# A change to a kernel

A Trainium2 kernel in raw Bass. Each change is traced through the code before it is run; then its result is given, and at the end why.

## The inputs

The reference program's inputs, by name, type and shape:

~~~text
x: float32 [16, 128, 128]
ctx_1024: float32 [16, 128, 128]
L0_xattn_Wq: float32 [128, 128]
L0_xattn_bq: float32 [128]
L0_xattn_Wk: float32 [128, 128]
L0_xattn_bk: float32 [128]
L0_xattn_Wv: float32 [128, 128]
L0_xattn_bv: float32 [128]
L0_xattn_Wo: float32 [128, 128]
L0_xattn_bo: float32 [128]
L0_ffn_router_w: float32 [128, 8]
L0_ffn_router_b: float32 [8]
L0_ffn_w1: float32 [8, 128, 1024]
L0_ffn_b1: float32 [8, 1024]
L0_ffn_w2: float32 [8, 512, 128]
L0_ffn_b2: float32 [8, 128]
~~~

## The kernel

This version passes the check below. Parts that the changes do not touch are left out, as marked.

~~~python
import concourse.bass as bass
from concourse import mybir
from contextlib import ExitStack
B = 16
S = 128
D = 128
HEADS = 16
HD = D // HEADS
E = 8
F = 512
PAIRS = B // 2
TOKENS = B * S
TILES = TOKENS // S + E - 1
TOKEN_COL, EXPERT_COL = 2 * D, 2 * D + 1
WIDTH = 2 * D + 2
NO_TOKEN = 2 * TOKENS
FIRST = 4
PARTS = 3
SLOTS = 6
ROWS = SLOTS * HD
DEPTH = 64
HALF = HEADS // 2
EPS = 1e-5
def xattn_ffn(nc, x, ctx_in, columns, row_vectors, w1, b1, w2, b2, out):
    f32, bf16, f16 = mybir.dt.float32, mybir.dt.bfloat16, mybir.dt.float16
    i32, u32 = mybir.dt.int32, mybir.dt.uint32
    ALU = mybir.AluOpType
    ACT = mybir.ActivationFunctionType
    X = mybir.AxisListType.X
    qk_dram = nc.dram_tensor("qk_stacked", (PAIRS, 2, ROWS, 2, HALF, 2 * S), bf16).ap()
    tiles_dram = nc.dram_tensor("tile_rows", (TILES * S, WIDTH), f32).ap()
    with ExitStack() as stack:
        def sb(name, shape, dt=f32):
            return stack.enter_context(nc.sbuf_tensor(name, shape, dt))
        def sem(name):
            return stack.enter_context(nc.semaphore(name))
        ident = sb("ident", [128, 128])
        ident_bf = sb("ident_bf", [128, 128], bf16)
# ... lines 39 to 42 left out
        number = sb("number", [128, E])
        token_no = sb("token_no", [128, 2], i32)
        empty = sb("empty", [128, WIDTH])
        eps = sb("eps", [128, 1])
        power = sb("power", [128, B])
        columns_sb = sb("columns_sb", [128, 4 * D + E + 3])
        wq_sb, wk_sb, wv_sb, wo_sb = (columns_sb[:, k * D:(k + 1) * D] for k in range(4))
# ... lines 50 to 73 left out
        rowmax = [sb(f"rowmax{u}", [128, HEADS]) for u in range(2)]
        maxres = [sb(f"maxres{u}", [128, HEADS]) for u in range(2)]
        maxparts = [sb(f"maxparts{u}", [128, 2, 8, HALF], bf16) for u in range(2)]
        maxT = [sb(f"maxT{u}", [128, S], bf16) for u in range(2)]
# ... lines 78 to 80 left out
        rsum = sb("rsum", [128, HEADS])
        att = sb("att", [128, HEADS, HD])
        attT = sb("attT", [128, S])
        rows = sb("rows", [128, 4, WIDTH])
        stats2 = sb("stats2", [128, 6])
        mv2 = [sb(f"mv2{u}", [128, 2]) for u in range(2)]
        var2 = [sb(f"var2{u}", [128, 1]) for u in range(2)]
        rstd2 = [sb(f"rstd2{u}", [128, 1]) for u in range(2)]
        x2T = sb("x2T", [128, S])
        logits = sb("logits", [128, 2, E])
        top = sb("top", [128, 2, 8])
        topi = sb("topi", [128, 2, 8], u32)
        onehot = sb("onehot", [128, 2, E], bf16)
        seen = sb("seen", [128, E], bf16)
        filled = sb("filled", [128, E])
        current = sb("current", [128, E])
        another = sb("another", [128, E])
        origin = sb("origin", [128, E])
        handed_out = sb("handed_out", [128, 1])
        counts = sb("counts", [128, 3 * E])
        short = sb("short", [128, E])
        one_more = sb("one_more", [128, E])
        current_now = sb("current_now", [128, E])
        jump = sb("jump", [128, E])
        added = [sb(f"added{k}", [128, 4 + E]) for k in range(4)]
        grown = sb("grown", [128, E])
        in_new = sb("in_new", [128, 2, E])
        place = sb("place", [128, 2, E])
        placef = sb("placef", [128, 2])
        zero = sb("zero", [128, 2], u32)
        placei = sb("placei", [128, 2], u32)
        place_at = sb("place_at", [128, 2], u32)
        numbers = [sb(f"numbers{q}", [128, 1], u32) for q in range(4)]
        expert = [sb(f"expert{q}", [1, 1], u32) for q in range(4)]
# ... lines 115 to 123 left out
        bank = [stack.enter_context(nc.psum_tensor(f"bank{n}", [128, 512], f32)) for n in range(8)]
# ... lines 125 to 134 left out
        a_mm, max_ok, maxparts_ok, maxT_mm, maxT_ok = (
            sem(n) for n in ("a_mm", "max_ok", "maxparts_ok", "maxT_mm", "maxT_ok"))
        b_mm, probs_ok, vpad_ok, pv_mm, oT_ok, o_mm, att_ok, attT_mm, attT_ok, wo_mm = (
            sem(n) for n in ("b_mm", "probs_ok", "vpad_ok", "pv_mm", "oT_ok", "o_mm", "att_ok",
                             "attT_mm", "attT_ok", "wo_mm"))
        x2_var, x2_rstd, x2n_ok, x2T_mm, x2T_ok, lg_mm, lg_read = (
            sem(n) for n in ("x2_var", "x2_rstd", "x2n_ok", "x2T_mm", "x2T_ok", "lg_mm", "lg_read"))
        onehot_ok, rank_mm, rank_read, counts_ok, jump_ok, routed, wo_read = (
            sem(n) for n in ("onehot_ok", "rank_mm", "rank_read", "counts_ok", "jump_ok", "routed", "wo_read"))
        tiles_empty = sem("tiles_empty")
        placed = [sem("placed0"), sem("placed1")]
        loaded = [sem(f"loaded{q}") for q in range(4)]
# ... lines 147 to 151 left out
        N_IN_FFN = 3 * E + 1
        def wait(eng, s, value):
            if isinstance(value, int) and value <= 0:
                return
            eng.wait_ge(s, value)
        def run_front(eng, ahead, step, depth=1, before_last=lambda: None):
            for k in range(depth):
                ahead(k, k % 2)
            for k in range(2):
                ahead(k + depth, (k + depth) % 2)
                step(k, k % 2, 0)
            with eng.Fori(1, PAIRS // 2 - 1) as i:
                for u in range(2):
                    ahead(2 * i + u + depth, (u + depth) % 2)
                    step(2 * i + u, u, i)
            for k in range(PAIRS - 2, PAIRS):
                if k + depth < PAIRS:
                    ahead(k + depth, (k + depth) % 2)
                if k == PAIRS - 1:
                    before_last()
                step(k, k % 2, k // 2)
        def slot(slot_fn, b):
            slot_fn(b, b // 2, b % 2, b // 2 % 2, 0 <= b < B, b + 1 < B, 1 <= b <= B, 2 <= b <= B + 1,
                    b % 2 == 0 and b >= 4)
        def run_slots(eng, slot_fn):
            for b in range(4):
                slot(slot_fn, b)
            with eng.Fori(1, B // 4 - 1) as i:
                for k in range(4):
                    slot_fn(4 * i + k, 2 * i + k // 2, k % 2, k // 2, True, True, True, True, k % 2 == 0)
            for b in range(B - 4, B + 3):
                slot(slot_fn, b)
        def run_tiles(eng, step_fn):
            def peeled(j):
                step_fn(j, j // 4, j % 4, lambda k: 0 <= j + k < TILES)
            for j in range(4):
                peeled(j)
            with eng.Fori(1, (TILES - 3) // 4) as i:
                for q in range(4):
                    step_fn(4 * i + q, i, q, lambda k: True)
            for j in range(4 * ((TILES - 3) // 4), TILES + 2):
                peeled(j)
# ... lines 194 to 198 left out
            def write_parts(pair, u):
                sp.wait_ge(parts_ok, 2 * pair + 2)
                dst = qk_dram[bass.ds(pair, 1), :, :, :, :, :].rearrange(
                    "o q (r d) p i t -> (d p i) (o q r) t", r=SLOTS)
                sp.dma_start(dst, parts[u][:, :, :]).then_inc(qk_out[u], 16)
            def load_qk(pair, c):
                for h in range(2):
                    src = qk_dram[bass.ds(pair, 1), :, :, h, :, :].rearrange("o q k i t -> k (o q) (i t)")
                    dst = qk[c][64 * h:64 * h + ROWS, :, :, :].rearrange("k q i t -> k q (i t)")
                    sp.dma_start(dst, src).then_inc(qk_in, 16)
            def load_expert(e):
                sp.dma_start(w1_sb[:, bass.ds(e * (2 * F), 2 * F)],
                             w1[bass.ds(e, 1), :, :].rearrange("o p f -> (o p) f")).then_inc(in_ffn, 16)
                sp.dma_start(w2_sb[:, bass.ds(e * F, F)].rearrange("p (c d) -> p c d", d=D),
                             w2[bass.ds(e, 1), :, :].rearrange("o (c p) d -> p (o c) d", p=128)
                             ).then_inc(in_ffn, 16)
                sp.dma_start(b1_sb[:, bass.ds(e * (2 * F), 2 * F)],
                             b1[bass.ds(e, 1), :].rearrange("o f -> (o f)").partition_broadcast(128)
                             ).then_inc(in_ffn, 16)
# ... lines 218 to 232 left out
            def slot_fn(b, p, u, c, now, nxt, prev, prev2, route):
                if now and u == 0 and not (isinstance(p, int) and p in (0, PAIRS - 1)):
                    sp.wait_ge(qk_in, 32 * (p + 1))
                    wait(sp, b_mm, 4 * b)
                    load_qk(p + 1, 1 - c)
                if now and u == 1:
                    load_expert(p)
                if isinstance(b, int) and b == B - 1:
                    sp.dma_start(b2_sb[:, :], b2.partition_broadcast(128)).then_inc(in_ffn, 16)
            run_slots(sp, slot_fn)
            def load_tile(j, q):
                sp.dma_start(got[q][:, :], tiles_dram[bass.ds(j * S, S), :]).then_inc(loaded[q], 16)
# ... lines 245 to 248 left out
            def step_fn(j, i, q, has):
                if has(3):
                    wait(sp, gotT_mm, j)
                    wait(sp, base_ok, j)
                    load_tile(j + 3, (q + 3) % 4)
            run_tiles(sp, step_fn)
        @block.gpsimd
        def _(pool):
# ... lines 257 to 291 left out
            for h in range(2):
                for a in range(PARTS):
# ... lines 294 to 297 left out
                    pool.drain()
            g.tensor_copy(ident_bf[:, :], ident[:, :]).then_inc(consts, 1)
            with pool.Fori(0, PAIRS // 2) as i:
                for u in range(2):
                    pair = 2 * i + u
                    pool.wait_ge(high_ok, pair + 1)
                    g.tensor_tensor(resid[u][:, :, :], qkf[u][:, :, :], parts[u][:, 0::SLOTS, :],
                                    ALU.subtract).then_inc(resid_ok, 1)
            pool.wait_ge(obias_ready, 1)
            pool.wait_ge(v_ok, PAIRS)
            def hand_out(p):
                pool.wait_ge(counts_ok, p - 1)
                g.tensor_tensor(short[:, :], counts[:, 2 * E:3 * E], filled[:, :], ALU.subtract)
                g.tensor_copy(current_now[:, :], current[:, :])
                pool.drain()
                g.tensor_scalar(one_more[:, :], short[:, :], 0.0, float(S), ALU.is_gt, ALU.mult)
                g.tensor_scalar(another[:, :], short[:, :], float(S), float(S), ALU.is_gt, ALU.mult)
                pool.drain()
                g.tensor_tensor(added[0][:, 4:], one_more[:, :], another[:, :], ALU.add)
                g.tensor_scalar(grown[:, :], short[:, :], 0.0, None, ALU.is_gt)
                pool.drain()
                g.tensor_tensor(added[1][:, 4:], added[0][:, 4:], added[0][:, 3:3 + E], ALU.add)
                g.tensor_tensor(filled[:, :], filled[:, :], added[0][:, 4:], ALU.add)
                pool.drain()
                g.tensor_tensor(added[2][:, 4:], added[1][:, 4:], added[1][:, 2:2 + E], ALU.add)
                g.tensor_tensor(origin[:, :], filled[:, :], current[:, :], ALU.add)
                pool.drain()
                g.tensor_tensor(added[3][:, 4:], added[2][:, 4:], added[2][:, 0:E], ALU.add)
                g.tensor_scalar(origin[:, :], origin[:, :], handed_out[:, 0:1], None, ALU.subtract)
                pool.drain()
                g.tensor_tensor(jump[:, :], added[3][:, 4:], origin[:, :], ALU.subtract).then_inc(jump_ok, 1)
                g.tensor_tensor(handed_out[:, :], handed_out[:, :], added[3][:, 3 + E:4 + E], ALU.add)
                pool.drain()
                g.tensor_tensor(grown[:, :], grown[:, :], jump[:, :], ALU.mult)
                pool.drain()
                g.tensor_tensor(current[:, :], current[:, :], grown[:, :], ALU.add)
            def scatter_rows(q, c):
                pool.wait_ge(routed, q + 1)
                g.tensor_tensor(place_at[:, :], placei[:, :], zero[:, :], ALU.add)
                pool.drain()
                for k in range(2):
                    g.indirect_dma_start(tiles_dram[:, :], bass.IndirectOffsetOnAxis(place_at[:, k:k + 1], 0),
                                         rows[:, 2 * c + k, :], None).then_inc(placed[k], 16)
            def slot_fn(b, p, u, c, now, nxt, prev, prev2, route):
                if nxt:
                    wait(pool, pv_mm, 4 * b)
                    g.tensor_copy(vpad[1 - u][:, :, 0:HD],
                                  v_all[:, bass.ds(b + 1, 1), :].rearrange("k o (h c) -> k (o h) c", h=HEADS)
                                  ).then_inc(vpad_ok, 1)
                if now:
                    xb = xb_all[:, bass.ds(b, 1), :].rearrange("t o d -> t (o d)")
                    g.tensor_tensor(xb, xb, obias[:, :], ALU.add).then_inc(xb_ready, 1)
                if route:
                    hand_out(p)
                if prev:
                    w = 1 - u
                    row = rows[:, 2 * c if u else 2 * (1 - c) + 1, :]
                    pool.wait_ge(x2_var, b)
                    g.tensor_tensor(var2[w][:, :], mv2[w][:, 1:2], eps[:, :], ALU.add)
                    pool.drain()
                    g.tensor_tensor(rstd2[w][:, :], var2[w][:, :], power[:, 0:1], ALU.pow)
                    pool.drain()
                    g.tensor_scalar(row[:, D:2 * D], row[:, 0:D], mv2[w][:, 0:1], rstd2[w][:, 0:1],
                                    ALU.subtract, ALU.mult).then_inc(x2n_ok, 1)
                if route:
                    scatter_rows(p - 2, c)
            slot(slot_fn, -1)
# ... lines 365 to 367 left out
            def note_expert(j, i, q, used):
                pool.wait_ge(loaded[q], 16 * (i + 1))
                wait(pool, y_mm, used)
                g.tensor_tensor(expert[q][:, :], got[q][0:1, EXPERT_COL:WIDTH].bitcast(u32), zero[0:1, 0:1],
                                ALU.add).then_inc(expert_ok, 1)
            note_expert(0, 0, 0, 0)
            def step_fn(j, i, q, has):
                if has(1):
                    note_expert(j + 1, i + (q + 1) // 4, (q + 1) % 4, j - 2)
                if has(0):
# ... lines 378 to 384 left out
                    g.tensor_tensor(base[q][:, :], got[q][:, 0:D], b2_sb[:, bass.ds(e * D, D)],
                                    ALU.add).then_inc(base_ok, 1)
                elif has(-2):
                    pool.wait_ge(final_ok, j - 1)
# ... lines 389 to 397 left out
        def _(act):
# ... lines 399 to 403 left out
            def evac_T(pair, u):
                act.wait_ge(T_mm, pair + 1)
                wait(act, V_mm, pair - 1)
                a.copy(stagedT[u][:, :], bank[u][:, :]).then_inc(T_ok, 1)
            def evac_P(pair, u, half):
                act.wait_ge(P_mm, pair + 1)
                wait(act, resid_ok, pair - 1)
                a.activation(qkf[u][:, 0, :], bank[2 + u][:, 0:2 * S], ACT.Identity, bias=bq_sb[:, 0:1])
                a.activation(qkf[u][:, 1, :], bank[2 + u][:, 2 * S:4 * S], ACT.Identity,
                             bias=bk_sb[:, 0:1]).then_inc(qkf_ok, 1)
                act.wait_ge(qkf_ok, pair + 1)
                wait(act, qk_out[u], 16 * half)
                a.copy(parts[u][:, 0::SLOTS, :], qkf[u][:, :, :]).then_inc(high_ok, 1)
                act.wait_ge(V_mm, pair + 1)
                a.copy(v_all[:, bass.ds(2 * pair, 2), :].rearrange("k b d -> k (b d)"),
                       bank[4 + u][:, 0:2 * D]).then_inc(v_ok, 1)
            def slot_fn(b, p, u, c, now, nxt, prev, prev2, route):
                def exps(f):
                    act.wait_ge(b_mm, 4 * b + f + 1)
                    wait(act, pv_mm, 4 * b + f - 3)
                    a.activation(probsT[f][:, :], bank[2 + f % 2][:, :], ACT.Exp,
                                 scale=float(HD) ** -0.5).then_inc(probs_ok, 1)
                if now:
                    for f in range(4):
                        exps(f)
                if prev2:
                    act.wait_ge(x2T_mm, b - 1)
                    wait(act, lg_mm, b - 2)
                    a.copy(x2T[:, :], bank[7][:, 0:S]).then_inc(x2T_ok, 1)
                if prev:
                    act.wait_ge(attT_mm, b)
                    wait(act, wo_mm, b - 1)
                    a.copy(attT[:, :], bank[6][:, 0:S]).then_inc(attT_ok, 1)
                if nxt:
                    act.wait_ge(maxT_mm, b + 2)
                    a.copy(maxT[1 - u][:, :], bank[6][:, 0:S // 2].bitcast(bf16)).then_inc(maxT_ok, 1)
                if now:
                    act.wait_ge(pv_mm, 4 * b + 4)
                    wait(act, o_mm, b)
                    a.copy(oT[:, :], bank[4][:, :]).then_inc(oT_ok, 1)
            run_front(act, evac_T, evac_P, before_last=lambda: slot(slot_fn, -1))
            run_slots(act, slot_fn)
            def step_fn(j, i, q, has):
                u = q % 2
                if has(1):
                    act.wait_ge(gotT_mm, j + 2)
                    wait(act, h_mm, j)
                    a.copy(gotT[1 - u][:, :], bank[6][:, 0:S]).then_inc(gotT_ok, 1)
                if has(0):
                    act.wait_ge(gate_ok, j + 1)
                    wait(act, hid_ok, j - 1)
                    a.activation(sig[u][:, :], gate[u][:, :], ACT.Sigmoid).then_inc(sig_ok, 1)
                if has(-1):
                    act.wait_ge(hidT_mm, j)
                    wait(act, y_mm, j - 2)
                    a.copy(hidT[1 - u][:, :], bank[5 - u][:, :]).then_inc(hidT_ok, 1)
            act.wait_ge(gotT_mm, 1)
            a.copy(gotT[0][:, :], bank[6][:, 0:S]).then_inc(gotT_ok, 1)
            run_tiles(act, step_fn)
        @block.vector
        def _(dve):
# ... lines 465 to 478 left out
            def stage(pair, u):
                wait(dve, T_mm, pair - 1)
                if isinstance(pair, int) and 2 * pair == FIRST:
                    dve.wait_ge(x_rstd, 2)
                for k in range(2):
                    b = bass.ds(2 * pair + k, 1)
                    v.tensor_scalar(staged[u][:, k, :], x_all[:, b, :].rearrange("t o d -> t (o d)"),
                                    mv1[:, b, 0:1].rearrange("t o d -> t (o d)"), rstd1[:, b],
                                    ALU.subtract, ALU.mult)
                v.tensor_copy(staged[u][:, 2:4, :], ctx_all[:, bass.ds(2 * pair, 2), :]).then_inc(staged_ok, 1)
            def split(pair, u, half):
                s = parts[u]
                dve.wait_ge(high_ok, pair + 1)
                dve.wait_ge(resid_ok, pair + 1)
                v.tensor_copy(s[:, 1::SLOTS, :], resid[u][:, :, :])
                v.tensor_copy(s[:, 3:5, :], s[:, 0:1, :].to_broadcast([128, 2, 2 * S]))
                v.tensor_copy(s[:, 8:12:3, :], s[:, 6:7, :].to_broadcast([128, 2, 2 * S]))
                dve.drain()
                v.tensor_tensor(s[:, 2:11:8, :], resid[u][:, :, :], s[:, 1::SLOTS, :], ALU.subtract
                                ).then_inc(parts_ok, 1)
                v.tensor_copy(s[:, 5:10:4, :], s[:, 1::SLOTS, :]).then_inc(parts_ok, 1)
            def slot_fn(b, p, u, c, now, nxt, prev, prev2, route):
                w = 1 - u
                def maxes(f):
                    dve.wait_ge(a_mm, 4 * b + f + 5)
                    v.tensor_reduce(rowmax[w][:, 4 * f:4 * f + 4],
                                    bank[f % 2][:, :].rearrange("t (j k) -> t j k", j=4), X, ALU.max
                                    ).then_inc(max_ok, 1)
                def take_ranks():
                    dve.wait_ge(rank_mm, p - 1)
                    v.tensor_copy(counts[:, :], bank[6][:, 0:3 * E]).then_inc(rank_read, 1)
                    dve.drain()
                    v.tensor_tensor(in_new[:, :, :], counts[:, 0:2 * E].rearrange("t (k e) -> t k e", k=2),
                                    filled[:, :].unsqueeze(1).to_broadcast([128, 2, E]), ALU.is_ge
                                    ).then_inc(counts_ok, 1)
                if nxt:
                    for f in range(4):
                        maxes(f)
                        if f == 1 and route:
                            take_ranks()
                if route and not nxt:
                    take_ranks()
                mp = maxparts[w]
                top_in = rowmax[w][:, :].rearrange("t (p i) -> t p i", p=2)
                res = maxres[w][:, :].rearrange("t (p i) -> t p i", p=2)
                o = bank[5][:, :].rearrange("t (h c) -> t h c", c=32)
                dve.drain()
                if nxt:
                    v.tensor_copy(mp[:, :, 0, :], top_in)
                if prev:
                    dve.wait_ge(o_mm, b)
                    v.reciprocal(rsum[:, :], o[:, :, HD])
                dve.drain()
                if nxt:
                    v.tensor_tensor(res, top_in, mp[:, :, 0, :], ALU.subtract)
                if prev:
                    wait(dve, attT_mm, b - 1)
                    v.tensor_tensor(att[:, :, :], o[:, :, 0:HD],
                                    rsum[:, :].unsqueeze(2).to_broadcast([128, HEADS, HD]),
                                    ALU.mult).then_inc(att_ok, 1)
                if nxt:
                    dve.drain()
                    v.tensor_copy(mp[:, :, 1, :], res)
                    dve.drain()
                    v.tensor_tensor(mp[:, :, 2, :], res, mp[:, :, 1, :], ALU.subtract).then_inc(maxparts_ok, 1)
                if prev:
                    if u == 1:
                        wait(dve, placed[0], 16 * (p - 1))
                        wait(dve, placed[1], 16 * (p - 1))
                    last_row = rows[:, 2 * c if u else 2 * (1 - c) + 1, :]
                    dve.wait_ge(wo_mm, b)
                    dve.wait_ge(xb_ready, b)
                    v.tensor_tensor(last_row[:, 0:D], bank[7][:, 0:D],
                                    xb_all[:, bass.ds(b - 1, 1), :].rearrange("t o d -> t (o d)"), ALU.add
                                    ).then_inc(wo_read, 1)
                    dve.drain()
                    v.bn_stats(stats2[:, :], last_row[:, 0:D])
                    dve.drain()
                    v.bn_aggr(mv2[w][:, :], stats2[:, :]).then_inc(x2_var, 1)
                if prev2:
                    dve.wait_ge(lg_mm, b - 1)
                    v.tensor_tensor(logits[:, u, :], bank[5][:, 0:E], rb_sb[:, :], ALU.add).then_inc(lg_read, 1)
                    if u == 1:
                        dve.drain()
                        for k in range(2):
                            v.max(top[:, k, :], logits[:, k, :])
                        dve.drain()
                        for k in range(2):
                            v.max_index(topi[:, k, :], top[:, k, :], logits[:, k, :])
                        dve.drain()
                        v.tensor_tensor(onehot[:, :, :], number[:, :].unsqueeze(1).to_broadcast([128, 2, E]),
                                        topi[:, :, 0:1].to_broadcast([128, 2, E]), ALU.is_equal
                                        ).then_inc(onehot_ok, 1)
                if route:
                    ranks = counts[:, 0:2 * E].rearrange("t (k e) -> t k e", k=2)
                    over_pair = lambda a: a[:, :].unsqueeze(1).to_broadcast([128, 2, E])
                    meta = rows[:, 2 * c:2 * c + 2, :]
                    v.tensor_tensor(seen[:, :], seen[:, :], onehot[:, 0, :], ALU.add)
                    v.tensor_copy(meta[:, :, TOKEN_COL:EXPERT_COL].bitcast(u32), token_no[:, :].unsqueeze(2))
                    v.tensor_copy(meta[:, :, EXPERT_COL:WIDTH].bitcast(u32), topi[:, :, 0:1])
                    dve.wait_ge(jump_ok, p - 1)
                    v.tensor_tensor(place[:, :, :], ranks, over_pair(current_now), ALU.add)
                    dve.drain()
                    v.tensor_tensor(in_new[:, :, :], in_new[:, :, :], over_pair(jump), ALU.mult)
                    v.tensor_tensor(seen[:, :], seen[:, :], onehot[:, 1, :], ALU.add)
                    v.tensor_scalar(token_no[:, :], token_no[:, :], 2 * S, None, ALU.add)
                    dve.drain()
                    v.tensor_tensor(place[:, :, :], place[:, :, :], in_new[:, :, :], ALU.add)
                    dve.drain()
                    v.tensor_tensor(place[:, :, :], place[:, :, :], onehot[:, :, :], ALU.mult)
                    dve.drain()
                    v.tensor_reduce(placef[:, :], place[:, :, :], X, ALU.add)
                    dve.drain()
                    v.tensor_copy(placei[:, :], placef[:, :]).then_inc(routed, 1)
            run_front(dve, stage, split, depth=2, before_last=lambda: slot(slot_fn, -1))
            dve.wait_ge(obias_mm, 1)
            v.tensor_tensor(obias[:, :], bank[6][:, 0:D], bo_sb[:, :], ALU.add).then_inc(obias_ready, 1)
            run_slots(dve, slot_fn)
            dve.wait_ge(in_ffn, 16 * N_IN_FFN)
            dve.wait_ge(expert_ok, 1)
            def step_fn(j, i, q, has):
                u = q % 2
                if has(0):
                    e = dve.value_load(expert[q][0:1, 0:1].bitcast(i32), min_val=0, max_val=E - 1)
                    dve.wait_ge(h_mm, j + 1)
                    v.tensor_tensor(gate[u][:, :], bank[1 + 2 * u][:, :],
                                    b1_sb[:, bass.ds(e * (2 * F) + F, F)], ALU.add).then_inc(gate_ok, 1)
                    v.tensor_tensor(up[u][:, :], bank[2 * u][:, :],
                                    b1_sb[:, bass.ds(e * (2 * F), F)], ALU.add).then_inc(up_ok, 1)
                if has(-2):
                    k = (q - 2) % 4
                    dve.wait_ge(y_mm, j - 1)
                    dve.wait_ge(base_ok, j - 1)
                    v.tensor_tensor(final[k][:, :], bank[7][:, 0:D], base[k][:, :], ALU.add).then_inc(final_ok, 1)
                if has(0):
                    if has(1):
# ... lines 615 to 617 left out
                    wait(dve, hidT_mm, j - 1)
                    v.tensor_tensor(hid[u][:, :], up[u][:, :], sig[u][:, :], ALU.mult).then_inc(hid_ok, 1)
            run_tiles(dve, step_fn)
        @block.tensor
        def _(pe):
# ... lines 623 to 625 left out
            def transposes(pair, u):
                pe.wait_ge(staged_ok, pair + 1)
                wait(pe, T_ok, pair - 1)
                for k in range(4):
                    last = t.transpose(bank[u][:, k * S:(k + 1) * S], staged[u][:, k, :], ident[:, :])
                last.then_inc(T_mm, 1)
            def project(pair, u, half):
                pe.wait_ge(T_ok, pair + 1)
                wait(pe, qkf_ok, pair - 1)
                t.matmul(bank[2 + u][:, 0:2 * S], wq_sb[:, :], stagedT[u][:, 0:2 * S], start=True, stop=True)
                t.matmul(bank[2 + u][:, 2 * S:4 * S], wk_sb[:, :], stagedT[u][:, 2 * S:4 * S],
                         start=True, stop=True).then_inc(P_mm, 1)
                wait(pe, v_ok, pair - 1)
                for k in range(2):
                    last = t.matmul(bank[4 + u][:, k * D:(k + 1) * D], stagedT[u][:, (2 + k) * S:(3 + k) * S],
                                    wv_sb[:, :], start=True, stop=True)
                last.then_inc(V_mm, 1)
            def slot_fn(b, p, u, c, now, nxt, prev, prev2, route):
# ... lines 644 to 646 left out
                def scores_for_max(f):
                    if f == 0 and u == 1:
                        pe.wait_ge(qk_in, 32 * (p + 2))
                    wait(pe, max_ok, 4 * b + f + 3)
                    lo = 64 * (f // 2)
                    for j in range(4):
                        i = 4 * (f % 2) + j
                        last = t.matmul(bank[f % 2][:, j * S:(j + 1) * S], next_qk[lo:lo + DEPTH, 0, i, :],
                                        next_qk[lo:lo + DEPTH, 1, i, :], start=True, stop=True)
                    last.then_inc(a_mm, 1)
                def scores_T(f):
                    if f == 0:
                        pe.wait_ge(maxT_ok, b + 1)
                    wait(pe, probs_ok, 4 * b + f - 1)
                    lo = 64 * (f // 2)
                    for j in range(4):
                        i = 4 * (f % 2) + j
                        dst = bank[2 + f % 2][:, j * S:(j + 1) * S]
                        t.matmul(dst, this_qk[lo:lo + DEPTH, 1, i, :], this_qk[lo:lo + DEPTH, 0, i, :],
                                 start=True, stop=False)
                        last = t.matmul(dst, pick[:, 4 * f + j:4 * f + j + 1].to_broadcast([128, S]), maxT[u][:, :],
                                        start=False, stop=True)
                    last.then_inc(b_mm, 1)
                def times_v(f):
                    pe.wait_ge(probs_ok, 4 * b + f + 1)
                    if f == 0:
                        pe.wait_ge(vpad_ok, b + 1)
                    for j in range(4):
                        last = t.matmul(bank[4][32 * j:32 * j + 32, f * S:(f + 1) * S], vpad[u][:, 4 * f + j, :],
                                        probsT[f][:, j * S:(j + 1) * S], start=True, stop=True)
                    last.then_inc(pv_mm, 1)
                def back_to_queries():
                    pe.wait_ge(oT_ok, b)
                    wait(pe, lg_read, b - 2)
                    for f in range(4):
                        last = t.transpose(bank[5][:, f * S:(f + 1) * S], oT[:, f * S:(f + 1) * S], ident[:, :])
                    last.then_inc(o_mm, 1)
                def ranks():
                    pe.wait_ge(onehot_ok, p - 1)
                    r = bank[6]
                    t.matmul(r[:, 0:E], below[:, :], onehot[:, 0, :], start=True, stop=False)
                    t.matmul(r[:, 0:E], ones_bf[:, :], seen[:, :], start=False, stop=True)
                    t.matmul(r[:, E:2 * E], below[:, :], onehot[:, 1, :], start=True, stop=False)
                    t.matmul(r[:, E:2 * E], ones_bf[:, :], onehot[:, 0, :], start=False, stop=False)
                    t.matmul(r[:, E:2 * E], ones_bf[:, :], seen[:, :], start=False, stop=True)
                    for k in range(2):
                        t.matmul(r[:, 2 * E:3 * E], ones_bf[:, :], onehot[:, k, :], start=(k == 0), stop=False)
                    t.matmul(r[:, 2 * E:3 * E], ones_bf[:, :], seen[:, :], start=False, stop=True
                             ).then_inc(rank_mm, 1)
                if now:
                    scores_T(0)
                if nxt:
                    scores_for_max(0)
                if route:
                    ranks()
                if now:
                    scores_T(1)
                if nxt:
# ... lines 705 to 712 left out
                    scores_for_max(3)
                if now:
                    times_v(0)
                    scores_T(3)
                    times_v(1)
                if prev2:
                    pe.wait_ge(x2n_ok, b - 1)
                    wait(pe, wo_read, b - 1)
                    t.transpose(bank[7][:, 0:S], rows[:, 2 * (1 - c) + u, D:2 * D], ident[:, :]).then_inc(x2T_mm, 1)
                if now:
                    times_v(2)
                if prev:
                    pe.wait_ge(att_ok, b)
                    if route:
                        pe.wait_ge(rank_read, p - 1)
                    t.transpose(bank[6][:, 0:S], att[:, :, :].rearrange("t h c -> t (h c)"),
                                ident[:, :]).then_inc(attT_mm, 1)
                if prev2:
                    pe.wait_ge(x2T_ok, b - 1)
                    if not prev:
                        pe.wait_ge(lg_read, b - 2)
                    t.matmul(bank[5][:, 0:E], x2T[:, :], rw_sb[:, :], start=True, stop=True).then_inc(lg_mm, 1)
                if now:
                    times_v(3)
                if prev:
                    pe.wait_ge(attT_ok, b)
                    t.matmul(bank[7][:, 0:D], attT[:, :], wo_sb[:, :], start=True, stop=True).then_inc(wo_mm, 1)
                if nxt:
                    pe.wait_ge(maxparts_ok, b + 2)
                    t.transpose(bank[6][:, 0:S // 2].bitcast(bf16), maxparts[w][:, :, :, :].rearrange(
                        "t p a i -> t (p a i)"), ident_bf[:, :]).then_inc(maxT_mm, 1)
            def first_scores():
                pe.wait_ge(T_ok, PAIRS)
                pe.wait_ge(consts, 2)
                slot(slot_fn, -1)
            run_front(pe, transposes, project, before_last=first_scores)
            pe.wait_ge(maxT_ok, 1)
            pe.wait_ge(bv_ready, 1)
            t.matmul(bank[6][:, 0:D], bv_cols[:, :], wo_sb[:, :], start=True, stop=True).then_inc(obias_mm, 1)
            pe.wait_ge(qkf_ok, PAIRS)
            pe.wait_ge(v_ok, PAIRS)
# ... lines 754 to 756 left out
            def tile_T(j, q, i):
                pe.wait_ge(loaded[q], 16 * (i + 1))
                t.transpose(bank[6][:, 0:S], got[q][:, D:2 * D], ident[:, :]).then_inc(gotT_mm, 1)
# ... lines 760 to 790 left out
def kernel(x, ctx_1024, L0_xattn_Wq, L0_xattn_bq, L0_xattn_Wk, L0_xattn_bk, L0_xattn_Wv, L0_xattn_bv,
# ... lines 792 to 809 left out
    args = [nc.dram_tensor(n, a.shape, mybir.dt.from_np(a.dtype), kind="ExternalInput").ap()
            for n, a in arrays.items()]
    out = nc.dram_tensor("out", (TOKENS, D), mybir.dt.float32, kind="ExternalOutput").ap()
# ... lines 813 to 816 left out
~~~

## The check

Each version is built for the chip and then run in the instruction-level simulator with its race detector on. The run must end, and the outputs must be finite and agree with the reference within bounds. A version can fail by a data race, a semaphore race, a deadlock, NaN or inf, wrong values, a read of memory that it has not written, or a refusal by the build. The simulator fills memory that was never written with NaN and refuses most reads of bytes that still belong to an earlier tile.

## Change 1, to the kernel above

~~~diff
--- before.py
+++ after.py
@@ -100,7 +100,6 @@
         counts = sb("counts", [128, 3 * E])
         short = sb("short", [128, E])
         one_more = sb("one_more", [128, E])
-        current_now = sb("current_now", [128, E])
         jump = sb("jump", [128, E])
         added = [sb(f"added{k}", [128, 4 + E]) for k in range(4)]
         grown = sb("grown", [128, E])
@@ -108,7 +107,6 @@
         place = sb("place", [128, 2, E])
         placef = sb("placef", [128, 2])
         zero = sb("zero", [128, 2], u32)
-        placei = sb("placei", [128, 2], u32)
         place_at = sb("place_at", [128, 2], u32)
         numbers = [sb(f"numbers{q}", [128, 1], u32) for q in range(4)]
         expert = [sb(f"expert{q}", [1, 1], u32) for q in range(4)]
@@ -139,8 +137,8 @@
                              "attT_mm", "attT_ok", "wo_mm"))
         x2_var, x2_rstd, x2n_ok, x2T_mm, x2T_ok, lg_mm, lg_read = (
             sem(n) for n in ("x2_var", "x2_rstd", "x2n_ok", "x2T_mm", "x2T_ok", "lg_mm", "lg_read"))
-        onehot_ok, rank_mm, rank_read, counts_ok, jump_ok, routed, wo_read = (
-            sem(n) for n in ("onehot_ok", "rank_mm", "rank_read", "counts_ok", "jump_ok", "routed", "wo_read"))
+        onehot_ok, rank_mm, rank_read, meta_ok, wo_read = (
+            sem(n) for n in ("onehot_ok", "rank_mm", "rank_read", "meta_ok", "wo_read"))
         tiles_empty = sem("tiles_empty")
         placed = [sem("placed0"), sem("placed1")]
         loaded = [sem(f"loaded{q}") for q in range(4)]
@@ -306,15 +304,18 @@
             pool.wait_ge(obias_ready, 1)
             pool.wait_ge(v_ok, PAIRS)
             def hand_out(p):
-                pool.wait_ge(counts_ok, p - 1)
+                ranks = counts[:, 0:2 * E].rearrange("t (k e) -> t k e", k=2)
+                over_pair = lambda a: a[:, :].unsqueeze(1).to_broadcast([128, 2, E])
+                pool.wait_ge(rank_read, p - 1)
                 g.tensor_tensor(short[:, :], counts[:, 2 * E:3 * E], filled[:, :], ALU.subtract)
-                g.tensor_copy(current_now[:, :], current[:, :])
+                g.tensor_tensor(place[:, :, :], ranks, over_pair(current), ALU.add)
                 pool.drain()
                 g.tensor_scalar(one_more[:, :], short[:, :], 0.0, float(S), ALU.is_gt, ALU.mult)
                 g.tensor_scalar(another[:, :], short[:, :], float(S), float(S), ALU.is_gt, ALU.mult)
                 pool.drain()
                 g.tensor_tensor(added[0][:, 4:], one_more[:, :], another[:, :], ALU.add)
                 g.tensor_scalar(grown[:, :], short[:, :], 0.0, None, ALU.is_gt)
+                g.tensor_tensor(in_new[:, :, :], ranks, over_pair(filled), ALU.is_ge)
                 pool.drain()
                 g.tensor_tensor(added[1][:, 4:], added[0][:, 4:], added[0][:, 3:3 + E], ALU.add)
                 g.tensor_tensor(filled[:, :], filled[:, :], added[0][:, 4:], ALU.add)
@@ -325,15 +326,22 @@
                 g.tensor_tensor(added[3][:, 4:], added[2][:, 4:], added[2][:, 0:E], ALU.add)
                 g.tensor_scalar(origin[:, :], origin[:, :], handed_out[:, 0:1], None, ALU.subtract)
                 pool.drain()
-                g.tensor_tensor(jump[:, :], added[3][:, 4:], origin[:, :], ALU.subtract).then_inc(jump_ok, 1)
+                g.tensor_tensor(jump[:, :], added[3][:, 4:], origin[:, :], ALU.subtract)
                 g.tensor_tensor(handed_out[:, :], handed_out[:, :], added[3][:, 3 + E:4 + E], ALU.add)
                 pool.drain()
+                g.tensor_tensor(in_new[:, :, :], in_new[:, :, :], over_pair(jump), ALU.mult)
                 g.tensor_tensor(grown[:, :], grown[:, :], jump[:, :], ALU.mult)
                 pool.drain()
+                g.tensor_tensor(place[:, :, :], place[:, :, :], in_new[:, :, :], ALU.add)
                 g.tensor_tensor(current[:, :], current[:, :], grown[:, :], ALU.add)
+                pool.drain()
+                g.tensor_tensor(place[:, :, :], place[:, :, :], onehot[:, :, :], ALU.mult)
             def scatter_rows(q, c):
-                pool.wait_ge(routed, q + 1)
-                g.tensor_tensor(place_at[:, :], placei[:, :], zero[:, :], ALU.add)
+                g.tensor_reduce(placef[:, :], place[:, :, :], X, ALU.add)
+                pool.drain()
+                pool.wait_ge(meta_ok, q + 1)
+                pool.drain()
+                g.tensor_copy(place_at[:, :], placef[:, :])
                 pool.drain()
                 for k in range(2):
                     g.indirect_dma_start(tiles_dram[:, :], bass.IndirectOffsetOnAxis(place_at[:, k:k + 1], 0),
@@ -351,14 +359,10 @@
                     hand_out(p)
                 if prev:
                     w = 1 - u
-                    row = rows[:, 2 * c if u else 2 * (1 - c) + 1, :]
                     pool.wait_ge(x2_var, b)
                     g.tensor_tensor(var2[w][:, :], mv2[w][:, 1:2], eps[:, :], ALU.add)
                     pool.drain()
-                    g.tensor_tensor(rstd2[w][:, :], var2[w][:, :], power[:, 0:1], ALU.pow)
-                    pool.drain()
-                    g.tensor_scalar(row[:, D:2 * D], row[:, 0:D], mv2[w][:, 0:1], rstd2[w][:, 0:1],
-                                    ALU.subtract, ALU.mult).then_inc(x2n_ok, 1)
+                    g.tensor_tensor(rstd2[w][:, :], var2[w][:, :], power[:, 0:1], ALU.pow).then_inc(x2_rstd, 1)
                 if route:
                     scatter_rows(p - 2, c)
             slot(slot_fn, -1)
@@ -436,7 +440,7 @@
                     a.copy(attT[:, :], bank[6][:, 0:S]).then_inc(attT_ok, 1)
                 if nxt:
                     act.wait_ge(maxT_mm, b + 2)
-                    a.copy(maxT[1 - u][:, :], bank[6][:, 0:S // 2].bitcast(bf16)).then_inc(maxT_ok, 1)
+                    a.copy(maxT[1 - u][:, :], bank[7][:, 0:S // 2].bitcast(bf16)).then_inc(maxT_ok, 1)
                 if now:
                     act.wait_ge(pv_mm, 4 * b + 4)
                     wait(act, o_mm, b)
@@ -504,92 +508,83 @@
                     v.tensor_reduce(rowmax[w][:, 4 * f:4 * f + 4],
                                     bank[f % 2][:, :].rearrange("t (j k) -> t j k", j=4), X, ALU.max
                                     ).then_inc(max_ok, 1)
-                def take_ranks():
-                    dve.wait_ge(rank_mm, p - 1)
-                    v.tensor_copy(counts[:, :], bank[6][:, 0:3 * E]).then_inc(rank_read, 1)
+                if nxt:
+                    maxes(0)
+                    maxes(1)
+                if prev:
+                    dve.wait_ge(o_mm, b)
+                    o = bank[5][:, :].rearrange("t (h c) -> t h c", c=32)
+                    v.reciprocal(rsum[:, :], o[:, :, HD])
+                if prev2:
+                    dve.wait_ge(x2_rstd, b - 1)
+                    row = rows[:, 2 * (1 - c) + u, :]
+                    v.tensor_scalar(row[:, D:2 * D], row[:, 0:D], mv2[u][:, 0:1], rstd2[u][:, 0:1],
+                                    ALU.subtract, ALU.mult).then_inc(x2n_ok, 1)
+                if prev:
                     dve.drain()
-                    v.tensor_tensor(in_new[:, :, :], counts[:, 0:2 * E].rearrange("t (k e) -> t k e", k=2),
-                                    filled[:, :].unsqueeze(1).to_broadcast([128, 2, E]), ALU.is_ge
-                                    ).then_inc(counts_ok, 1)
-                if nxt:
-                    for f in range(4):
-                        maxes(f)
-                        if f == 1 and route:
-                            take_ranks()
-                if route and not nxt:
-                    take_ranks()
-                mp = maxparts[w]
-                top_in = rowmax[w][:, :].rearrange("t (p i) -> t p i", p=2)
-                res = maxres[w][:, :].rearrange("t (p i) -> t p i", p=2)
-                o = bank[5][:, :].rearrange("t (h c) -> t h c", c=32)
-                dve.drain()
-                if nxt:
-                    v.tensor_copy(mp[:, :, 0, :], top_in)
-                if prev:
-                    dve.wait_ge(o_mm, b)
-                    v.reciprocal(rsum[:, :], o[:, :, HD])
-                dve.drain()
-                if nxt:
-                    v.tensor_tensor(res, top_in, mp[:, :, 0, :], ALU.subtract)
-                if prev:
                     wait(dve, attT_mm, b - 1)
                     v.tensor_tensor(att[:, :, :], o[:, :, 0:HD],
                                     rsum[:, :].unsqueeze(2).to_broadcast([128, HEADS, HD]),
                                     ALU.mult).then_inc(att_ok, 1)
-                if nxt:
-                    dve.drain()
+                if route:
+                    dve.wait_ge(rank_mm, p - 1)
+                    v.tensor_copy(counts[:, :], bank[6][:, 0:3 * E]).then_inc(rank_read, 1)
+                if nxt:
+                    maxes(2)
+                    maxes(3)
+                mp = maxparts[w]
+                top_in = rowmax[w][:, :].rearrange("t (p i) -> t p i", p=2)
+                res = maxres[w][:, :].rearrange("t (p i) -> t p i", p=2)
+                meta = rows[:, 2 * c:2 * c + 2, :]
+                dve.drain()
+                if nxt:
+                    v.tensor_copy(mp[:, :, 0, :], top_in)
+                if route:
+                    v.tensor_tensor(seen[:, :], seen[:, :], onehot[:, 0, :], ALU.add)
+                dve.drain()
+                if nxt:
+                    v.tensor_tensor(res, top_in, mp[:, :, 0, :], ALU.subtract)
+                if route:
+                    v.tensor_tensor(seen[:, :], seen[:, :], onehot[:, 1, :], ALU.add)
+                    v.tensor_copy(meta[:, :, TOKEN_COL:EXPERT_COL].bitcast(u32), token_no[:, :].unsqueeze(2))
+                dve.drain()
+                if nxt:
                     v.tensor_copy(mp[:, :, 1, :], res)
+                if route:
+                    v.tensor_copy(meta[:, :, EXPERT_COL:WIDTH].bitcast(u32), topi[:, :, 0:1]).then_inc(meta_ok, 1)
+                    v.tensor_scalar(token_no[:, :], token_no[:, :], 2 * S, None, ALU.add)
+                if nxt:
                     dve.drain()
                     v.tensor_tensor(mp[:, :, 2, :], res, mp[:, :, 1, :], ALU.subtract).then_inc(maxparts_ok, 1)
                 if prev:
+                    last_row = rows[:, 2 * c if u else 2 * (1 - c) + 1, :]
                     if u == 1:
                         wait(dve, placed[0], 16 * (p - 1))
                         wait(dve, placed[1], 16 * (p - 1))
-                    last_row = rows[:, 2 * c if u else 2 * (1 - c) + 1, :]
                     dve.wait_ge(wo_mm, b)
                     dve.wait_ge(xb_ready, b)
-                    v.tensor_tensor(last_row[:, 0:D], bank[7][:, 0:D],
+                    v.tensor_tensor(last_row[:, 0:D], bank[6][:, 0:D],
                                     xb_all[:, bass.ds(b - 1, 1), :].rearrange("t o d -> t (o d)"), ALU.add
                                     ).then_inc(wo_read, 1)
-                    dve.drain()
-                    v.bn_stats(stats2[:, :], last_row[:, 0:D])
-                    dve.drain()
-                    v.bn_aggr(mv2[w][:, :], stats2[:, :]).then_inc(x2_var, 1)
                 if prev2:
                     dve.wait_ge(lg_mm, b - 1)
                     v.tensor_tensor(logits[:, u, :], bank[5][:, 0:E], rb_sb[:, :], ALU.add).then_inc(lg_read, 1)
-                    if u == 1:
-                        dve.drain()
-                        for k in range(2):
-                            v.max(top[:, k, :], logits[:, k, :])
-                        dve.drain()
-                        for k in range(2):
-                            v.max_index(topi[:, k, :], top[:, k, :], logits[:, k, :])
-                        dve.drain()
-                        v.tensor_tensor(onehot[:, :, :], number[:, :].unsqueeze(1).to_broadcast([128, 2, E]),
-                                        topi[:, :, 0:1].to_broadcast([128, 2, E]), ALU.is_equal
-                                        ).then_inc(onehot_ok, 1)
-                if route:
-                    ranks = counts[:, 0:2 * E].rearrange("t (k e) -> t k e", k=2)
-                    over_pair = lambda a: a[:, :].unsqueeze(1).to_broadcast([128, 2, E])
-                    meta = rows[:, 2 * c:2 * c + 2, :]
-                    v.tensor_tensor(seen[:, :], seen[:, :], onehot[:, 0, :], ALU.add)
-                    v.tensor_copy(meta[:, :, TOKEN_COL:EXPERT_COL].bitcast(u32), token_no[:, :].unsqueeze(2))
-                    v.tensor_copy(meta[:, :, EXPERT_COL:WIDTH].bitcast(u32), topi[:, :, 0:1])
-                    dve.wait_ge(jump_ok, p - 1)
-                    v.tensor_tensor(place[:, :, :], ranks, over_pair(current_now), ALU.add)
+                dve.drain()
+                if prev:
+                    v.bn_stats(stats2[:, :], last_row[:, 0:D])
+                if prev2 and u == 1:
+                    for k in range(2):
+                        v.max(top[:, k, :], logits[:, k, :])
+                dve.drain()
+                if prev:
+                    v.bn_aggr(mv2[w][:, :], stats2[:, :]).then_inc(x2_var, 1)
+                if prev2 and u == 1:
+                    for k in range(2):
+                        v.max_index(topi[:, k, :], top[:, k, :], logits[:, k, :])
                     dve.drain()
-                    v.tensor_tensor(in_new[:, :, :], in_new[:, :, :], over_pair(jump), ALU.mult)
-                    v.tensor_tensor(seen[:, :], seen[:, :], onehot[:, 1, :], ALU.add)
-                    v.tensor_scalar(token_no[:, :], token_no[:, :], 2 * S, None, ALU.add)
-                    dve.drain()
-                    v.tensor_tensor(place[:, :, :], place[:, :, :], in_new[:, :, :], ALU.add)
-                    dve.drain()
-                    v.tensor_tensor(place[:, :, :], place[:, :, :], onehot[:, :, :], ALU.mult)
-                    dve.drain()
-                    v.tensor_reduce(placef[:, :], place[:, :, :], X, ALU.add)
-                    dve.drain()
-                    v.tensor_copy(placei[:, :], placef[:, :]).then_inc(routed, 1)
+                    v.tensor_tensor(onehot[:, :, :], number[:, :].unsqueeze(1).to_broadcast([128, 2, E]),
+                                    topi[:, :, 0:1].to_broadcast([128, 2, E]), ALU.is_equal
+                                    ).then_inc(onehot_ok, 1)
             run_front(dve, stage, split, depth=2, before_last=lambda: slot(slot_fn, -1))
             dve.wait_ge(obias_mm, 1)
             v.tensor_tensor(obias[:, :], bank[6][:, 0:D], bo_sb[:, :], ALU.add).then_inc(obias_ready, 1)
@@ -683,6 +678,7 @@
                     last.then_inc(o_mm, 1)
                 def ranks():
                     pe.wait_ge(onehot_ok, p - 1)
+                    pe.wait_ge(wo_read, b - 1)
                     r = bank[6]
                     t.matmul(r[:, 0:E], below[:, :], onehot[:, 0, :], start=True, stop=False)
                     t.matmul(r[:, 0:E], ones_bf[:, :], seen[:, :], start=False, stop=True)
@@ -717,12 +713,12 @@
                     times_v(1)
                 if prev2:
                     pe.wait_ge(x2n_ok, b - 1)
-                    wait(pe, wo_read, b - 1)
                     t.transpose(bank[7][:, 0:S], rows[:, 2 * (1 - c) + u, D:2 * D], ident[:, :]).then_inc(x2T_mm, 1)
                 if now:
                     times_v(2)
                 if prev:
                     pe.wait_ge(att_ok, b)
+                    wait(pe, wo_read, b - 1)
                     if route:
                         pe.wait_ge(rank_read, p - 1)
                     t.transpose(bank[6][:, 0:S], att[:, :, :].rearrange("t h c -> t (h c)"),
@@ -732,15 +728,15 @@
                     if not prev:
                         pe.wait_ge(lg_read, b - 2)
                     t.matmul(bank[5][:, 0:E], x2T[:, :], rw_sb[:, :], start=True, stop=True).then_inc(lg_mm, 1)
+                if nxt:
+                    pe.wait_ge(maxparts_ok, b + 2)
+                    t.transpose(bank[7][:, 0:S // 2].bitcast(bf16), maxparts[w][:, :, :, :].rearrange(
+                        "t p a i -> t (p a i)"), ident_bf[:, :]).then_inc(maxT_mm, 1)
                 if now:
                     times_v(3)
                 if prev:
                     pe.wait_ge(attT_ok, b)
-                    t.matmul(bank[7][:, 0:D], attT[:, :], wo_sb[:, :], start=True, stop=True).then_inc(wo_mm, 1)
-                if nxt:
-                    pe.wait_ge(maxparts_ok, b + 2)
-                    t.transpose(bank[6][:, 0:S // 2].bitcast(bf16), maxparts[w][:, :, :, :].rearrange(
-                        "t p a i -> t (p a i)"), ident_bf[:, :]).then_inc(maxT_mm, 1)
+                    t.matmul(bank[6][:, 0:D], attT[:, :], wo_sb[:, :], start=True, stop=True).then_inc(wo_mm, 1)
             def first_scores():
                 pe.wait_ge(T_ok, PAIRS)
                 pe.wait_ge(consts, 2)
~~~

### Trace

1. Hunks in order.
- Declarations: `current_now`, `placei`, `counts_ok`, `jump_ok` and `routed` go; `meta_ok` comes. `x2_rstd` existed already.
- Pool `hand_out`: takes over `place` and `in_new`, now waiting on `rank_read`.
- Pool `scatter_rows`: reduces `placef`, waits on `meta_ok`, copies to `place_at`.
- Pool slot: stops at `rstd2` and increments `x2_rstd`.
- ACT: reads maxT from bank 7.
- DVE slot: reordered, gains the x2n normalisation, and reads the wo product from bank 6.
- PE `ranks`: gains `pe.wait_ge(wo_read, b - 1)`.
- PE x2T transpose: loses its `wo_read` wait.
- PE attT transpose: gains a `wo_read` wait.
- PE maxT transpose: moves earlier and to bank 7. The wo matmul moves to bank 6.

2. Removed names. `counts_ok`, `jump_ok` and `routed` had their waits in `hand_out`, the DVE route block and `scatter_rows`; all of those are rewritten. `current_now` and `placei` have no printed reader left. `kernel`, `slot_fn` and `step_fn` are partly left out; nothing is inferred from those lines.

3. Is `place` on Pool ordered against DVE's `counts` and `onehot`? At b=4, p=2, Pool waits `rank_read` >= 1, which rides on DVE's copy into `counts`. The last reader is `place * onehot`, followed by the var2 add, a drain, and the pow that increments `x2_rstd` to 4. DVE slot 5 waits `dve.wait_ge(x2_rstd, b - 1)`, value 4, before it rewrites `onehot`, and `counts` is rewritten only in slot 6. Each intermediate step inside `hand_out` has a drain before its reader. In particular, `place + in_new` follows the drain after the `jump` product. `current` is updated after the drain that follows its read. Closed for ordinary trips.

4. New Pool operands. `tensor_reduce` along X, comparisons and a copy from f32 to u32 all use SBUF only; no PSUM operand appears, which matters because the Trainium skill's PSUM page bars GpSimd from PSUM. `placef` is written by the reduce, then drained, then copied into `place_at`. The old u32 add is replaced by a converting copy, and `placei` did the same conversion on DVE.

5. Does DVE's x2n read settled values? At b=2, u=0: the wait is `x2_rstd` >= 1, and Pool slot 1 wrote `rstd2[0]` (w = 1 - 1 = 0), matching `rstd2[u]`. `mv2[0]` was aggregated in DVE slot 1. The row is `2 * (1 - c) + u`; at b=2, c=1, it is row 0, and slot 1 with c=0, u=1 wrote row `2 * c` = 0. At b=3, c=1, u=1 it reads row 1, and slot 2 wrote row `2 * (1 - 1) + 1` = 1. The addresses agree.

6. Rows against the scatter. `meta_ok` at b=4 rises after DVE has passed x2n of batches 0 and 1 (slots 2 and 3), so it covers those columns and TOKEN_COL. The rewriting of these rows starts at slot 5, behind `placed` >= 16 * (p - 1) = 16. One scatter has been issued by then, in slot 4. The count fits.

7. Bank 7: can maxT and x2T overlap? In a middle slot b=8 the x2T transpose comes first, PE waits `x2T_ok` >= 7, then the lg matmul, then maxT into bank 7. ACT reads maxT in slot 8. Slot 9 starts with `pe.wait_ge(maxT_ok, b + 1)` = 10; the slot 8 copy makes the count 10 (slot -1 gave 1). So slot 9's x2T transpose finds the bank read. At slot 15 the wait is 16, the last copy being slot 14's. Closed.

8. Bank 6 in a middle slot b=8: ranks wait `wo_read` >= 7, given by DVE slot 7. `rank_read` >= 3 then holds the attT transpose back. `attT_ok` >= 8 holds the wo matmul back, and DVE reads it after `wo_mm` >= 8. Writers and readers alternate behind waits.

9. Ordering cycle inside a middle slot? DVE needs maxes 0 and 1, then `o_mm`, x2n, att, ranks, then maxes 2 and 3. PE's `scores_for_max(3)` at b waits `max_ok` 4b + 6, which is met by `maxes(1)` as the (4(b+1)+2)th increment. PE's maxT wait needs `maxparts_ok` b + 2, which DVE gives before it needs `wo_mm`. No cycle in the printed lines.

10. Last trips of the new `ranks` wait. `run_slots` ends with `for b in range(B - 4, B + 3)`, so b runs 12..18. `slot` gives route as `b % 2 == 0 and b >= 4`, with no upper bound: b=16 and b=18 both route. How often does `wo_read` rise? Its printed increment stands under `if prev:`, and prev is `1 <= b <= B`, b=1..16, so its final value is 16.

11. b=16: ranks wait `onehot_ok` >= 7 and `wo_read` >= 15, both reachable. b=17 does not route. b=18: p=9, `pe.wait_ge(onehot_ok, p - 1)` wants 8, and onehot rises at b=3,5,...,17, eight times, so that passes. Next is `pe.wait_ge(wo_read, b - 1)` with b=18, which wants 17. Is it skipped? `ranks()` is called under `if route:` alone, and the call is direct, not through the helper that drops values <= 0.

12. Could another increment reach 17? The removed wait on x2T ran to b=17 and wanted 16, so 16 is the full count in the passing code too. DVE itself, in slot 18, waits `rank_mm` >= 8, which PE can only give after this wait. Pool's `hand_out(9)` waits `rank_read` >= 8, behind DVE. None of the three advances, and no later DVE tile code can run.

13. Weighing: the dependencies of steps 3 to 9 hold in ordinary slots, so no earlier race is found. The final routing slot asks for a seventeenth wo read that never happens, on every schedule. The forecast is a run that stops with PE, DVE and Pool waiting for ever in slot 18.

Verdict before the run: it deadlocks (chance of passing: 3 in 100).

### Result

The version was refused by the build.

~~~text
AssertionError: tensor_tensor on nc.gpsimd: is_ge with in0 dt.float32, in1 dt.float32 and out dt.float32 has no Pool-engine datapath: with a floating-point out the Pool engine runs only pow, or add, subtract and mult on floating-point inputs (neuron-cc: NCC_IBIR766 "the Pool engine only supports pow/add/subtract/mult for float TensorTensor", or NCC_IXCG966 / NCC_IXCG083 when in0 is a 32- or 64-bit integer); use nc.vector.tensor_tensor
  line 370, in _: run_slots(pool, slot_fn)
  line 179, in run_slots: slot_fn(4 * i + k, 2 * i + k // 2, k % 2, k // 2, True, True, True, True, k % 2 == 0)
  line 359, in slot_fn: hand_out(p)
  line 318, in hand_out: g.tensor_tensor(in_new[:, :, :], ranks, over_pair(filled), ALU.is_ge)
~~~

## Trying a fix

The message rejects `is_ge` in a Pool `tensor_tensor`: with a floating-point output Pool runs only pow, add, subtract and mult. The change moved the `in_new` comparison from DVE into `hand_out`. Step 4 passed it by checking memory only. The repair needs the same 0 or 1 before `in_new * jump`, reading `filled` before its update. A subtraction on the refused line, then a scalar comparison after the drain, stays on Pool, where `tensor_scalar` already runs `is_gt`. Two further faults need mending. Steps 10 and 11 found that `ranks` waits for `wo_read` 17 at b=18, with only 16 increments. Also at b=18 `prev` is false, so no drain separates `place * onehot` from the `tensor_reduce` in `scatter_rows`.

~~~diff
--- before.py
+++ after.py
@@ -316,7 +316,8 @@
                 g.tensor_tensor(added[0][:, 4:], one_more[:, :], another[:, :], ALU.add)
                 g.tensor_scalar(grown[:, :], short[:, :], 0.0, None, ALU.is_gt)
-                g.tensor_tensor(in_new[:, :, :], ranks, over_pair(filled), ALU.is_ge)
+                g.tensor_tensor(in_new[:, :, :], ranks, over_pair(filled), ALU.subtract)
                 pool.drain()
                 g.tensor_tensor(added[1][:, 4:], added[0][:, 4:], added[0][:, 3:3 + E], ALU.add)
+                g.tensor_scalar(in_new[:, :, :], in_new[:, :, :], 0.0, None, ALU.is_ge)
                 g.tensor_tensor(filled[:, :], filled[:, :], added[0][:, 4:], ALU.add)
                 pool.drain()
@@ -338,4 +339,5 @@
                 g.tensor_tensor(place[:, :, :], place[:, :, :], onehot[:, :, :], ALU.mult)
             def scatter_rows(q, c):
+                pool.drain()
                 g.tensor_reduce(placef[:, :], place[:, :, :], X, ALU.add)
                 pool.drain()
@@ -679,5 +681,6 @@
                 def ranks():
                     pe.wait_ge(onehot_ok, p - 1)
-                    pe.wait_ge(wo_read, b - 1)
+                    if prev:
+                        pe.wait_ge(wo_read, b - 1)
                     r = bank[6]
                     t.matmul(r[:, 0:E], below[:, :], onehot[:, 0, :], start=True, stop=False)
~~~

The ranks and fills are whole numbers far below 2^24, so the sign of their difference gives the old comparison. Existing drains separate subtraction, comparison and product. At b=18 `onehot_ok` >= 8 comes from DVE slot 17, after the sixteenth wo read, so bank 6 stays ordered without the skipped wait. The added drain covers the last reduction. The remaining risk is another build rule, chiefly for Pool's `tensor_reduce` or its converting copy, or a clash in left-out lines. Chance of passing: 66 in 100.

The patched version was refused by the build.

~~~text
AssertionError: assertion failed: (engine == EngineType::DVE &&
matches!(axis, AxisListType::X | AxisListType::XY | AxisListType::XYZ |
AxisListType::XYZW)) ||
(engine == EngineType::Pool &&
matches!(axis, AxisListType::C | AxisListType::XYZWC))
  line 372, in _: run_slots(pool, slot_fn)
  line 179, in run_slots: slot_fn(4 * i + k, 2 * i + k // 2, k % 2, k // 2, True, True, True, True, k % 2 == 0)
  line 369, in slot_fn: scatter_rows(p - 2, c)
  line 342, in scatter_rows: g.tensor_reduce(placef[:, :], place[:, :, :], X, ALU.add)
~~~

### A second try, on top of the first

The `is_ge` refusal is gone, and a second build refusal that it hid now shows. The first patch fell short by leaving this call in place. The message's condition allows axes X to XYZW only on DVE, while Pool may reduce only along C or XYZWC. Line 342, `g.tensor_reduce(placef[:, :], place[:, :, :], X, ALU.add)`, asks Pool for X. The change set it off by moving the reduction from DVE into `scatter_rows`; step 4 wrongly accepted it. The repair must sum the eight expert columns separately for both choices, without crossing partitions. Three elementwise additions halve 8 columns to 4, 2 and 1, with a drain before each dependent addition. Doing this on Pool keeps the routing there and needs no new handshake with DVE.

~~~diff
--- before.py
+++ after.py
@@ -340,5 +340,9 @@
             def scatter_rows(q, c):
                 pool.drain()
-                g.tensor_reduce(placef[:, :], place[:, :, :], X, ALU.add)
+                g.tensor_tensor(place[:, :, 0:4], place[:, :, 0:4], place[:, :, 4:8], ALU.add)
+                pool.drain()
+                g.tensor_tensor(place[:, :, 0:2], place[:, :, 0:2], place[:, :, 2:4], ALU.add)
+                pool.drain()
+                g.tensor_tensor(placef[:, :].unsqueeze(2), place[:, :, 0:1], place[:, :, 1:2], ALU.add)
                 pool.drain()
                 pool.wait_ge(meta_ok, q + 1)
~~~

Each addition uses floating-point SBUF operands and the allowed add. After the onehot product at most one expert column per choice is nonzero, so the three sums preserve the place exactly. Drains order the dependent additions, and the next `hand_out` rewrites all of `place` after the last drain. Remaining risks are a refusal of the copy from `placef` to unsigned `place_at`, or a race or wait cycle in left-out lines that no run has reached yet. Chance of passing: 70 in 100.

The patched version passed the check.

The run confirms that the patched version builds and passes the whole check; it was not run on a chip. For the check the patch cures both refusals and keeps the routing on Pool. It gives up the single reduction for three additions with drains. The `if prev:` guard and the drain that opens `scatter_rows` were not tested alone. That drain is needed only at b=18, since elsewhere `if prev:` already drains.

## Why change 1 failed

Two rules decide the case, and both come from the build's messages. The first limits which ALU operations a two-tensor instruction may use on Pool when its output is floating-point. The second ties the axis of `tensor_reduce` to the engine: reductions along the free dimensions alone belong to DVE, and Pool reduces only across partitions or over everything. Before the change both instructions stood on `v`, which protected them.

`counts`, `filled`, `in_new` and `place` are all declared through `sb` with its default `f32`. The slots peeled before the loop are b = 0 to 3, and `route` needs `b >= 4`, so the builder first reaches `hand_out` and `scatter_rows` inside the `Fori` of `run_slots`. The comparison comes first in that trip, which is why it hid the reduction.

On a chip. The build refuses this version, so no program exists and nothing reaches a chip.

The trace in hindsight. The forecast was wrong. Step 4 is the place. It passes comparisons and `tensor_reduce` along X because they use SBUF only. That tests the memory and assumes that the engine has the operation. The first run refused the comparison and the second the reduction; the converting copy that step 4 also passed did build.

The printed code gave a hint. Every printed Pool comparison before the change, such as `g.tensor_scalar(grown[:, :], short[:, :], 0.0, None, ALU.is_gt)`, is a `tensor_scalar`, and every printed `tensor_reduce` stood on `v`. That pattern raises the question; the rules settle it.

Steps 10 to 12 recount correctly, but the hang was never run, since the build stopped earlier. The patched version avoids it. Step 3 closed the drains for ordinary trips and did not return to b=18, where the last product has no drain before its reader. Step 13 erred in ranking a run-time hang first without settling that the kernel builds.

To carry over. When an instruction moves from the Vector engine to Pool, check its operation, its dtypes and, for a reduction, its axis, not only its memory: a two-tensor `is_ge` with a floating-point output and a `tensor_reduce` along X are both refused. Settle that before ranking any run-time fault first.
